# A change to a kernel

A Trainium2 kernel in raw Bass. Each change is traced through the code before it is run; then its result is given, and at the end why.

## The inputs

From the reference program:

~~~python
kernel_name = 'mk_gnn_preln_d1_gnn_r32_bc9a25'
~~~

The reference program's inputs, by name, type and shape:

~~~text
x: float32 [3125, 64]
src: int32 [53125]
dst: int32 [53125]
edge_attr_64: float32 [53125, 64]
L0_gnn_u: float32 [1, 16]
L0_gnn_W1a: float32 [128, 128]
L0_gnn_b1a: float32 [128]
L0_gnn_W1b: float32 [64, 128]
L0_gnn_b1b: float32 [64]
L0_gnn_W2a: float32 [128, 128]
L0_gnn_b2a: float32 [128]
L0_gnn_W2b: float32 [64, 128]
L0_gnn_b2b: float32 [64]
L0_gnn_Wr: float32 [64, 128]
L0_gnn_br: float32 [64]
~~~

## The kernel

This version passes the check below. Parts that the changes do not touch are left out, as marked.

~~~python
import math
from contextlib import ExitStack
import concourse.bass as bass
# ... lines 4 to 10 stand in the diff
        for fill in (128,) * 16 if kind == "O" else (TILE_A, TILE_B) * 8:
            lanes += [e + p if p < fill and e + p < E else -1 for p in range(128)]
            e += fill
    assert e >= E
    return lanes
def gnn_layer(nc, x_chunks, x, src_cols, dst, dst_blocks, dst_cols, edges_T, edges_rows, w_early, w_late, out):
    f32, i32, bf16, f32r = mybir.dt.float32, mybir.dt.int32, mybir.dt.bfloat16, mybir.dt.float32r
    ALU, ACT, AX = mybir.AluOpType, mybir.ActivationFunctionType, mybir.AxisListType
    N, D = x.shape
    HID = 128
    EP = edges_T.shape[1]
    GE, BE, K = 1024, 512, 8
    NG, NBK, NP = EP // GE, EP // BE, EP // GE // 2
# ... lines 24 to 30 stand in the diff
    UNIT, UNITS = TILE_A + TILE_B, K // 2
    assert (UNIT + NB) // 2 <= 128
# ... lines 33 to 39 stand in the diff
    KT = [K] * NG
    for v in (0, 1):
        KT[NG - 2 + v] = min(K, max(0, -(-(E_REAL - EDGE0[NP - 1] - v * GE) // 128)))
    LG = NG if KT[NG - 1] else NG - 1
    O_GROUPS = [g for g in range(LG) if ORDER[g // 2] == "O"]
    assert O_PAIRS[-1] == NP - 1 and KT[NG - 2] > 0
    PARTS = [UNITS if g in C_GROUPS else -(-KT[g] * 2 // K) for g in range(LG)]
# ... lines 47 to 53 stand in the diff
    assert window(0, 0) >= -PAD_L and max(window(i, blocks_of(i) - 1) for i in range(NP)) + 2 * WS <= N + PAD_R
    MAGIC = 1.5 * 2 ** 23
    EPS = 1e-5
    PAIRS = [5, 5, 2, 2, 2]
    PAIRED = [5, 5, 2]
    NPH, NCP = len(PAIRS), len(PAIRED)
# ... lines 60 to 69 left out
    C = [math.ceil((expected(ph) + 3.8 * math.sqrt(expected(ph))) / 128) for ph in range(NPH)]
# ... lines 71 to 73 left out
    BEGIN = [sum(C[:ph]) * NB * 128 for ph in range(NPH)]
    SLOTS = sum(C) * NB * 128
    SPILL = 2 * GE * max(PAIRS)
    RW, SW = HID + 16, HID + 2
    MARK, ONE, DEST = HID, HID + 1, HID + 2
    HW = DEST + 1
    CR = 3
    CU = UNITS * len(C_GROUPS)
    c_mean = [2 * UNITS * pairs * (UNIT / NB / 2 + 0.25) for pairs in PAIRED]
# ... lines 83 to 89 stand in the diff
    C_SLOTS = C_BEGIN[-1] + NB * C_CAP[-1] + CU * 128
    assert C_SLOTS < 2 ** 15
    XR, PR = 2, 2
    MIDDLE = 127.5
    SCALE = 256
# ... lines 95 to 100 left out
    ACT_FROM = 6
    EB, DB, WB, PB = 3, 4, 2, 4
    TPR = 12
    BUSY = 20
    RR = 4
# ... lines 106 to 116 left out
    def matmuls(v):
        kind, ph, b0, m = v
# ... lines 119 to 122 left out
    rounds = []
    after = [[] for _ in range(NG)]
    queues = [[v for v in sum_rounds if v[1] != NPH - 1], node_rounds]
    def ready(v, g):
        kind, ph = v[:2]
        return kind != "sum" or g >= END_GROUP[ph] + AFTER_PHASE[ph]
# ... lines 129 to 141 stand in the diff
        for queue in queues:
            while queue and ready(queue[0], g) and room >= matmuls(queue[0]):
                room -= matmuls(queue[0])
                after[g].append(len(rounds))
                rounds.append(queue.pop(0))
# ... lines 147 to 157 left out
    last_perm = [halves[1] for halves in perm_rounds]
    def last_touch(r):
        kind, ph, b0, m = rounds[r]
        return max([q for q in range(r) if rounds[q][0] == "sum" and rounds[q][2] < b0 + m and b0 < rounds[q][2] + rounds[q][3]],
                   default=None)
    with ExitStack() as ctx:
        def sb(name, shape, dt=f32):
            return ctx.enter_context(nc.sbuf_tensor(name, shape, dt))
# ... lines 166 to 196 left out
        stat = sb("stat", [BN, 4, NB])
        hT_all = sb("hT", [D + 1, PAD_L + N + PAD_R])
        hT = hT_all[:, PAD_L:PAD_L + N]
        xr = sb("xr", [BN, NB, D])
# ... lines 201 to 208 stand in the diff
        flag = sb("flag", [1, 1], i32)
        src_in = sb("src_in", [128, NG, K], i32)
        srcq = sb("srcq", [128, NG, K])
        mark = sb("mark", [128, NG, K])
# ... lines 213 to 220 left out
        dstb = sb("dstb", [128, DB // 2, GE], i32)
        eo = sb("eo", [128, EB, GE])
        pw = sb("pw", [128, WB, KW, HID])
        pay = sb("pay", [128, PB, K, RW])
# ... lines 225 to 231 stand in the diff
        x_lo = sb("x_lo", [TILE_A, XR, K, 128], f32r)
        perm = sb("perm", [TILE_A, PR, 4, 256], f32r)
        moved = sb("moved", [128, 2, 512])
        pwx = sb("pwx", [128, 2, KW, HW])
        near_c = sb("near_c", [128, NP, KW])
        place_one = sb("place_one", [128, 1])
# ... lines 238 to 244 stand in the diff
        picked = slot_t[:].rearrange("p k b -> p (k b)")[:, 0:NB * PK].rearrange("p (b k) -> p b k", b=NB)
        wx = sb("wx", [128, 2, PK])
        slot_x = sb("slot_x", [128, 2, PK])
        dest_x = sb("dest_x", [128, 2, PK])
# ... lines 249 to 264 left out
        pairs_dram = nc.dram_tensor("pairs_dram", (C_SLOTS, 2 * RW), f32, kind="Internal").ap()
# ... lines 266 to 278 left out
        dst_all = sb("dst_all", [128, NG * K], i32)
        bank = ctx.enter_context(nc.psum_tensor("bank", [128, 8, 512], f32))
        RANK_ALL = bank[:, 6, 0:(PK + 1) * NQ].rearrange("p (k b) -> p k b", b=NQ)
        RANK = RANK_ALL[:, 0:PK, :]
# ... lines 283 to 289 stand in the diff
            wm="weights_combined", we="combined_evacuated",
            oh="onehot_made", H="hidden_part_made", ev="hidden_part_relu", pos="slots_ready",
            rc="row_counts", rk="ranks_made", rkd="ranks_moved_on", rkf="ranks_checked",
            bc="windows_checked", bt="check_transposed", ct="counts_transposed", bd="least_count",
# ... lines 294 to 297 left out
        names.update(oha="onehot_made_by_scalar", ml="lanes_negated", sqo="distances_squared")
        S = {k: sem(v) for k, v in names.items()}
# ... lines 300 to 304 left out
        s_xe = [sem(f"paired_edges_loaded_{u}") for u in range(XR)]
        s_src, s_chk, s_dx = sem("src_loaded"), sem("check_loaded"), sem("dst_cols_loaded")
# ... lines 307 to 317 left out
        def region(ph, b, m):
            if ph >= NPH:
                p = ph - NPH
                first = C_BEGIN[p] + b * C_CAP[p]
                return pairs_dram[first:first + m * C_CAP[p], :].rearrange("(v p t) w -> p v (t w)", p=128, t=CT[p])
            first = BEGIN[ph] + b * C[ph] * 128
            return slots_dram[first:first + m * C[ph] * 128, :].rearrange("(v p t) w -> p v (t w)", p=128, t=C[ph])
        def round_tiles(r):
            kind, ph, b0, m = rounds[r]
# ... lines 327 to 332 left out
        def made(g):
            return PART0[g] + PARTS[g]
# ... lines 335 to 345 left out
        def ones_in(c):
            return 64 * (c % 2)
# ... lines 348 to 356 left out
        def _(sp):
# ... lines 358 to 389 left out
            def clear_chunks(p, piece):
# ... lines 391 to 393 left out
                sp.dma_start(per[b0:b1, C_LEAST[p]:, :].rearrange("b (p t) w -> p b (t w)", t=2),
                             zeros[0:n, :].unsqueeze(1).to_broadcast((n, b1 - b0, 4 * RW))).then_inc(s_cfill[p], 16)
# ... lines 396 to 403 left out
            sp.dma_start(hT[D:D + 1, ONES_EARLY:N].rearrange("o (a p) -> o a p", p=BN),
                         ones_row[:, 0:BN].unsqueeze(1).to_broadcast((1, (N - ONES_EARLY) // BN, BN))).then_inc(s_ones, 16)
# ... lines 406 to 409 left out
            load_edges(3)
            sp.wait_ge(S["zero"], 1)
            clear(0, 0)
# ... lines 413 to 419 stand in the diff
            clear(0, 3)
            load_edges(5)
            def load_round(r):
                kind, ph, b0, m = rounds[r]
# ... lines 424 to 472 left out
            for upto, parts in zip(OUT_AT, OUT_PARTS):
                hi = tails[upto - 1][1] + tails[upto - 1][2]
# ... lines 475 to 490 left out
        def _(pool):
            G = nc.gpsimd
            def count(t, pattern, first, down):
                return G.iota(t, pattern=pattern, base=first, channel_multiplier=down, allow_small_or_imprecise_dtypes=True)
# ... lines 495 to 500 left out
            pool.wait_ge(S["id"], 1)
            G.affine_select(out=ident[:], in_=ident[:], compare_op=ALU.not_equal, fill=1.0, base=0,
                            pattern=[[-1, 128]], channel_multiplier=1).then_inc(S["id"], 1)
            pool.wait_ge(S["id"], 2)
# ... lines 505 to 507 left out
            count(bucket_row[:], [[1, NQ]], 0, 0).then_inc(S["const"], 1)
            G.memset(all_rows[:], 1.0).then_inc(S["const"], 1)
# ... lines 510 to 512 left out
            G.memset(base[:, :, NB:NQ], float(SLOTS + SPILL)).then_inc(S["id"], 1)
            pool.wait_ge(S["id"], 3)
            G.affine_select(out=below[:], in_=below[:], compare_op=ALU.is_gt, fill=0.0, base=0,
                            pattern=[[1, 128]], channel_multiplier=-1).then_inc(S["const"], 1)
            for n in range(1, len(RUNS) - 1):
                last = lanes_from(n)
# ... lines 519 to 525 stand in the diff
            last.then_inc(S["late"], 1)
            pool.wait_ge(S["pad"], 1)
            for g in range(LG):
                if g in C_GROUPS:
                    c = C_GROUPS.index(g)
# ... lines 531 to 537 stand in the diff
                    continue
                n = O_GROUPS.index(g)
                u = n % PB
                if n == 2 * PAIRS_BEFORE_CLEAR:
                    pool.wait_ge(s_fill[0], 16 * len(CLEAR_PIECES))
                if n and n % 2 == 0 and n // 2 in STARTS:
                    pool.wait_ge(s_fill[STARTS.index(n // 2)], 16 * len(CLEAR_PIECES))
                pool.wait_ge(S["pos"], n + 1)
                pool.wait_ge(S["ev"], 1 if g == 0 else made(g))
                for k in range(KT[g]):
                    if g == 0 and k == K // 2:
                        pool.wait_ge(S["ev"], 2)
# ... lines 550 to 564 left out
        def _(dve):
            V = nc.vector
            done = [0]
            def link(ins):
                done[0] += 1
                ins.then_inc(S["v"], 1)
                dve.wait_ge(S["v"], done[0])
# ... lines 572 to 607 left out
            def ranks_a(j):
# ... lines 609 to 617 left out
                V.tensor_tensor(fours, twos_two[:, :, 0, :], twos_two[:, :, 1, :], ALU.add).then_inc(S["rc"], 1)
            def ranks_b(j):
                i = O_PAIRS[j]
                dve.wait_ge(S["rk"], j + 1)
# ... lines 622 to 628 stand in the diff
                    if n >= PB:
                        dve.wait_ge(s_sc[u], scatters_of(u, n))
                    V.tensor_copy(pay[:, u, :, MARK], mark[:, 2 * i + v, :])
                    V.tensor_copy(pos_i[:, u, :], pos[:, v * K:(v + 1) * K]).then_inc(S["pos"], 1)
# ... lines 633 to 642 left out
            def split_row(parts, row, unit, ready):
                link(V.tensor_scalar(parts[:], row, MAGIC * unit, -MAGIC * unit, ALU.add, ALU.add))
                V.tensor_tensor(parts[32:33, :], row[32:33, :], parts[32:33, :], ALU.subtract).then_inc(ready, 1)
            def late_lanes():
                dve.wait_ge(S["lane"], 2)
                link(V.tensor_scalar(lane[:, RUNS[1]:NP, :], lane[:, RUNS[1]:NP, :], 1.0 / PER_NODE, MAGIC, ALU.mult, ALU.add))
                link(V.tensor_scalar(lane[:, RUNS[1]:NP, :], lane[:, RUNS[1]:NP, :], -MAGIC, place[:], ALU.add, ALU.add))
                V.memset(one[:], 1.0)
                link(V.tensor_scalar(place_one[:], place[:], 1.0, None, ALU.add))
                V.tensor_scalar(near_c[:], lane[:], place_one[:], None, ALU.subtract)
# ... lines 653 to 659 stand in the diff
                V.tensor_scalar(slots_near, slot_no, -MIDDLE, None, ALU.add)
                V.memset(x_lo[:].bitcast(f32), 0.0)
                link(V.memset(pwx[:], 0.0))
                for s in range(2):
# ... lines 664 to 667 left out
                V.scalar_tensor_tensor(pwx[:, 1, :, ONE], place[:].to_broadcast((128, KW)), WS + SEEN - 0.5, pwx[:, 1, :, ONE], ALU.is_lt, ALU.mult
                                       ).then_inc(S["xw"], 1)
# ... lines 670 to 674 left out
            def chunk_steps(q):
# ... lines 676 to 681 left out
                link(V.scalar_tensor_tensor(steps_b, units, unit_p[0:UB, q:q + 1], steps_b, ALU.is_gt, ALU.mult))
                link(V.tensor_tensor(steps[:, q], steps_a, steps_b, ALU.add))
            def chunk_rows(r):
                kind, n, _, _ = rounds[r]
# ... lines 686 to 703 stand in the diff
                                dst_x[0:TILE_A, pair, lanes].unsqueeze(2).to_broadcast((TILE_A, K, SEEN)), ALU.is_equal)
                V.tensor_tensor(lo[:, :, edges_in(c)], staged[:, c % XR], hi[:, :, edges_in(c)].bitcast(f32), ALU.subtract).then_inc(S["xp"], 1)
            def unit_onehots(r):
                kind, c, half, _ = rounds[r]
# ... lines 708 to 713 left out
                V.tensor_tensor(perm[:, n % PR], slots_near[0:TILE_A].unsqueeze(1).to_broadcast((TILE_A, 4, 256)),
                                slot_x[0:TILE_A, c // 2 % 2, k:k + 4].unsqueeze(2).to_broadcast((TILE_A, 4, 256)), ALU.is_equal).then_inc(S["ohp"], 1)
            def take_row_counts(r):
                dve.wait_ge(S["ag"], r + 1)
                V.tensor_scalar(rows_m[:], bank[0:UNITS * NB, 4 + r % 2, 0:2], 0.5 + 2.0 ** -10, MAGIC, ALU.mult, ALU.add).then_inc(S["tk"], 1)
                dve.wait_ge(S["tk"], taken_by[r])
                V.tensor_scalar(rows_b[:], rows_m[:].unsqueeze(2).to_broadcast((UNITS * NB, 2, 128)), -MAGIC, None, ALU.add).then_inc(S["rb"], 1)
            def take_chunk_ranks(r):
                kind, n, _, _ = rounds[r]
                W = bank[:, 4 + r % 2, 0:NB * (PK + 1)].rearrange("p (b t) -> p b t", t=PK + 1)
                dve.wait_ge(S["ag"], r + 1)
                link(V.tensor_copy(c_carry[:], W[0:33, :, PK]))
                V.scalar_tensor_tensor(picked[:], W[:, :, 0:PK], -MIDDLE, eq_c[:], ALU.add, ALU.mult).then_inc(S["tk"], 1)
                dve.wait_ge(S["tk"], taken_by[r])
# ... lines 728 to 735 stand in the diff
                p = C_STARTS.index(n + 1) - 1
# ... lines 737 to 749 stand in the diff
                    dve.wait_ge(S["H"], made(O_GROUPS[n - EB]))
                for a in range(KW):
                    p = node_half(n)
                    V.tensor_scalar(eo[p, n % EB, a * HB:(a + 1) * HB], dstb[p, n % DB // 2, a * HB:(a + 1) * HB],
                                    lane[p, O_GROUPS[n] // 2, a:a + 1], None, ALU.is_equal).then_inc(S["oh"], 1)
            def hots(r):
                kind, ph, b0, m = rounds[r]
# ... lines 757 to 768 left out
            def summed(r):
                kind, ph, b0, m = rounds[r]
                return bank[0:BN, 4 + r % 2, 0:m * SW].rearrange("p (v w) -> p v w", w=SW)
            taken = set()
            def take(r):
                kind, ph, b0, m = rounds[r]
                if r in taken:
                    return
                taken.add(r)
                if kind == "perm":
                    return
                if kind == "ccount":
                    return take_row_counts(r)
                if kind == "crank":
                    return take_chunk_ranks(r)
                dve.wait_ge(S["ag"], r + 1)
                if kind == "sum":
                    if last_touch(r) is None:
                        dve.wait_ge(S["sz"], 1)
                    else:
                        dve.wait_ge(S["tk"], taken_by[last_touch(r)])
                    V.tensor_tensor(sums[:, b0:b0 + m, :], sums[:, b0:b0 + m, :], summed(r), ALU.add).then_inc(S["tk"], 1)
                elif kind == "h":
                    dve.wait_ge(s_xr, 16 * len(HALVES))
                    V.tensor_tensor(xr[:, b0:b0 + m, :], xr[:, b0:b0 + m, :], bank[0:BN, 4 + r % 2, 0:m * D].rearrange("p (b f) -> p b f", f=D),
                                    ALU.add).then_inc(S["tk"], 1)
# ... lines 795 to 829 stand in the diff
                link(V.tensor_reduce(bad[:, 3 + 2 * ph:4 + 2 * ph], region_fill[:, 0:NB], axis=AX.X, op=ALU.min))
                link(V.tensor_scalar(bad[:, 2 + 2 * ph:3 + 2 * ph], bad[:, 2 + 2 * ph:3 + 2 * ph], C[ph] * 128 + 0.5, None, ALU.is_gt))
                V.tensor_scalar(bad[:, 3 + 2 * ph:4 + 2 * ph], bad[:, 3 + 2 * ph:4 + 2 * ph], LEAST[ph] - 0.5, None, ALU.is_lt
                                ).then_inc(S["rkf"], 1)
# ... lines 834 to 838 left out
            def check_chunks(p):
# ... lines 840 to 844 left out
                link(V.tensor_scalar(bad[:, least:least + 1], bad[:, least:least + 1], SCALE * (C_LEAST[p] - 0.5), None, ALU.is_lt))
            def check_windows():
                dve.wait_ge(s_chk, 16)
                V.memset(beside_by[:, 0:1], float(1 - SEEN))
# ... lines 849 to 856 stand in the diff
            onehot(0)
            for i in range(NP):
                j = O_PAIRS.index(i) if i in O_PAIRS else None
                if i == 0:
                    link(V.tensor_scalar(mark[:], srci[:], 1.0, None, ALU.add))
                    V.memset(zeros[:, 2 * RW:], 0.0).then_inc(S["zero"], 1)
# ... lines 863 to 870 left out
                if i == 1:
# ... lines 872 to 874 left out
                    V.memset(sums[:], 0.0).then_inc(S["sz"], 1)
                    dve.wait_ge(S["const"], 4)
# ... lines 877 to 883 left out
                    chunk_steps(1)
                rounds_after(2 * i)
                if j is not None and j + 1 < len(O_PAIRS):
                    ranks_a(j + 1)
# ... lines 888 to 894 stand in the diff
                    take(r - 1)
            hots(NT0)
            take(NT0 - 1)
            dve.wait_ge(S["tk"], taken_by[NT0 - 1])
            link(V.tensor_reduce(bad[:, FIRST_BAD + 1:FIRST_BAD + 2], bad[:, 2:FIRST_BAD + 1], axis=AX.X, op=ALU.max))
            V.tensor_reduce(stat[:, 0, 0:1], sums[:, :, MARK], axis=AX.X, op=ALU.min).then_inc(S["bc"], 1)
            def take_tail(q):
# ... lines 902 to 905 left out
                V.tensor_tensor(tot[:, q % 2, 0:m, :], sums[:, b0:b0 + m, :], summed(r), ALU.add).then_inc(S["tk"], 1)
# ... lines 907 to 943 left out
            with dve.If(is_bad > 0):
# ... lines 945 to 950 left out
                for half in range(2):
# ... lines 952 to 957 left out
                    for b in range(NB):
                        last = V.tensor_copy(sums[:, b, half * 64:half * 64 + 65], slow_acc(b))
# ... lines 960 to 962 left out
                def step(ins):
# ... lines 964 to 981 left out
        def _(act):
            A = nc.scalar
            act.wait_ge(S["ones"], 1)
            A.activation(warm[:], place[0:1, :], ACT.Sqrt)
            def squares(part):
# ... lines 987 to 990 left out
                A.activation(xc[:, b0:b1, :], xc[:, b0:b1, :], ACT.Relu).then_inc(S["rx"], 1)
            def deviation(part):
                b0, b1 = X_PARTS[part]
                act.wait_ge(S["var"], part + 1)
                A.activation(stat[:, 2, b0:b1], stat[:, 1, b0:b1], ACT.Sqrt).then_inc(S["sd"], 1)
            def evacuate_hT(part):
                for a in range(parts_after[part - 1] if part else 0, parts_after[part]):
                    b0, n = hT_parts[a]
                    act.wait_ge(S["hTt"], a + 1)
                    A.copy(hT[0:D, b0 * BN:(b0 + n) * BN], bank[0:D, 4 + a % 2, 0:n * BN]).then_inc(S["hTe"], 1)
            def copy_window(g):
                act.wait_ge(S["pw"], g // 2 + 1)
                if g in C_GROUPS:
                    c = C_GROUPS.index(g)
                    if c == 0:
                        act.wait_ge(S["xw"], 1)
# ... lines 1007 to 1013 stand in the diff
                    act.wait_ge(S["H"], made(O_GROUPS[n - WB]))
                p, blocks = node_half(n), blocks_of(g // 2)
                A.copy(pw[p, n % WB, 0:blocks, :], bank[p, 7, 0:blocks * HID].rearrange("p (k h) -> p k h", h=HID)).then_inc(S["pc"], 1)
            def relu(g):
# ... lines 1018 to 1021 left out
                for half in range(PARTS[g]):
# ... lines 1023 to 1025 left out
                    A.activation(pay[:, u, k0:k1, 0:HID], bank[:, part % HIDDEN_BANKS, 0:(k1 - k0) * HID].rearrange("p (k h) -> p k h", h=HID),
                                 ACT.Relu).then_inc(S["ev"], 1)
            def onehot(n):
                g = O_GROUPS[n]
                act.wait_ge(s_dst[n % DB], 16 * (n // DB + 1))
                act.wait_ge(S["H"], made(O_GROUPS[n - EB]))
                if n == ACT_FROM:
                    act.wait_ge(S["ml"], 1)
                    act.wait_ge(S["oh"], KW * ACT_FROM)
                p = node_half(n)
                for half in range(PARTS[g]):
                    for a in range(half * KW // 2, (half + 1) * KW // 2):
                        last = A.activation(eo[p, n % EB, a * HB:(a + 1) * HB], dstb[p, n % DB // 2, a * HB:(a + 1) * HB], ACT.Square,
                                            bias=minus_lane[p, g // 2, a:a + 1])
                    last.then_inc(S["sqo"], 1)
                    act.wait_ge(S["sqo"], 2 * (n - ACT_FROM) + half + 1)
                    e = eo[p, n % EB, half * GE // 2:(half + 1) * GE // 2]
                    A.activation(e, e, ACT.Relu, scale=-1.0, bias=one[p, :]).then_inc(S["oha"], 1)
            def round_features(c):
# ... lines 1045 to 1050 stand in the diff
                if n >= 2:
                    kind, c, half, _ = rounds[unit_round[n - 2]]
                    act.wait_ge(S["H"], PART0[C_GROUPS[c]] + 2 * half + 2)
                act.wait_ge(S["ag"], r + 1)
                A.copy(moved[:, n % 2, :], bank[:, 4 + r % 2, :]).then_inc(S["ep"], 1)
            def relu_unit(c, u):
                part = PART0[C_GROUPS[c]] + u
# ... lines 1058 to 1065 stand in the diff
                A.copy(w2r[:], bank[:, 4, 128:128 + D])
                A.activation(z_bias[:], bank[:, 4, 192:193], ACT.Identity, bias=b2a)
                A.activation(v_row[:], bank[0:1, 4, 320:320 + HID], ACT.Identity, scale=-1.0)
                A.copy(wl[D:D + 1, 576:576 + D], bank[D:D + 1, 4, 256:256 + D]).then_inc(S["we"], 1)
# ... lines 1070 to 1079 left out
            evacuate_hT(1)
            copy_window(2)
            copy_window(3)
            relu(2)
# ... lines 1084 to 1101 stand in the diff
                if g == 6:
                    late_weights()
                if g in O_GROUPS and g + 1 in C_GROUPS:
                    round_features(C_GROUPS.index(g + 1))
                if g + EB in O_GROUPS and O_GROUPS.index(g + EB) >= ACT_FROM:
                    onehot(O_GROUPS.index(g + EB))
            def mean(q):
# ... lines 1109 to 1112 left out
                for v in range(m):
                    last = A.activation(sbar[:, q % 2, v, :], tot[:, q % 2, v, 0:HID], ACT.Copy, scale=cnt[:, q % 2, v, 1:2])
                last.then_inc(S["sb"], 1)
# ... lines 1116 to 1152 left out
        def _(pe):
            T = nc.tensor
            I = ident
            pe.wait_ge(S["id"], 2)
            def transpose_h(part):
                pe.wait_ge(S["h"], part + 1)
                for a in range(parts_after[part - 1] if part else 0, parts_after[part]):
# ... lines 1160 to 1162 left out
                    for v in range(n):
                        last = T.transpose(bank[0:D, 4 + a % 2, v * BN:(v + 1) * BN], h[:, b0 + v, :], I[0:BN, 0:BN])
                    last.then_inc(S["hTt"], 1)
            def project_windows(i):
# ... lines 1167 to 1175 left out
                for c in range(blocks_of(i)):
                    n0 = PAD_L + window(i, c)
                    last = T.matmul(bank[:, 7, c * HID:(c + 1) * HID], hT_all[:, n0:n0 + 2 * WS], we_in[0:D + 1, :], start=True, stop=True,
# ... lines 1179 to 1197 left out
            def ranks_before(j):
# ... lines 1199 to 1204 left out
                for f in range(PK // 4):
                    last = count_on(RANK_ALL[:, 4 * f + 4:PK + 1, :], all_rows[:], fours[:, f:f + 1, :].to_broadcast((128, PK - 4 * f - 3, NQ)))
                last.then_inc(S["rk"], 1)
            def hidden(g):
# ... lines 1209 to 1213 left out
                pe.wait_ge(S["pc"], g + 1)
                for k in range(KT[g]):
                    a, part = k * KW // K, PART0[g] + k * 2 // K
                    if k % (K // 2) == 0 and part >= HIDDEN_BANKS:
                        pe.wait_ge(S["ev"], part - HIDDEN_BANKS + 1)
                    if k % (K // KW) == 0:
# ... lines 1220 to 1226 stand in the diff
                        last.then_inc(S["H"], 1)
            def paired_hidden(c, half):
                g = C_GROUPS[c]
                if c < 2 and half == 0:
                    pe.wait_ge(s_wx[c], 16)
                if half == 0:
                    pe.wait_ge(S["pc"], g + 1)
                n = perm_no[perm_rounds[c][half]]
                pe.wait_ge(S["ep"], n + 1)
                for u in (2 * half, 2 * half + 1):
                    part = PART0[g] + u
# ... lines 1238 to 1244 stand in the diff
                kind, ph, b0, m = rounds[r]
                if r == 0:
                    pe.wait_ge(S["we"], 1)
                if r >= 2 and rounds[r - 2][0] == "perm":
                    pe.wait_ge(S["ep"], copied_by[r - 2])
# ... lines 1250 to 1252 left out
                if kind == "sum":
                    pe.wait_ge(S["oh2"], sum_no[r] + 1)
                    for v in range(m):
                        for t in range(TB[ph]):
                            n = v * TB[ph] + t
                            last = T.matmul(o[0:BN, v * SW:(v + 1) * SW], oh2[:, r % 2, n, :], rows[:, sum_no[r] % RR, n, 0:SW],
                                            start=(t == 0), stop=(t == TB[ph] - 1), skip_group_check=True)
                elif kind == "perm":
# ... lines 1261 to 1264 left out
                    for u in range(2):
                        for part in (x_hi, x_lo):
                            for t, lanes in enumerate((TILE_A, TILE_B)):
                                last = T.matmul(o[:, 256 * u:256 * u + 256], part[0:lanes, c % XR, 4 * half + 2 * u + t, :],
                                                perm[0:lanes, n % PR, 2 * u + t, :], start=(part is x_hi and t == 0), stop=(part is x_lo and t == 1),
                                                skip_group_check=True)
                elif kind == "ccount":
                    pe.wait_ge(S["eqc"], ph + 1)
                    tiles = eq_c[:].rearrange("p b (u q t) -> p q t (b u)", q=2, t=2)
                    for q in range(2):
                        for t in range(2):
                            last = T.matmul(o[0:UNITS * NB, q:q + 1], tiles[:, q, t], all_rows[:, 0:1], start=(t == 0), stop=(t == 1),
                                            skip_group_check=True)
                elif kind == "crank":
                    pe.wait_ge(S["rb"], ph + 1)
                    pe.wait_ge(S["cw"], ph + 1)
                    W = o[:, 0:NB * (PK + 1)].rearrange("p (b t) -> p b t", t=PK + 1)
# ... lines 1282 to 1285 left out
                    for q in range(2):
                        last = count_on(W, rows_b[:, q, :], steps[:, q])
                elif kind == "h":
                    for v in range(m):
                        last = T.matmul(o[0:BN, v * D:(v + 1) * D], hT_bucket[:, b0 + v, :], wrh_bias, start=True, stop=True,
                                        skip_group_check=True)
                elif kind == "z":
                    last = T.matmul(o[:, 0:m * BN].rearrange("p (b i) -> p b i", i=BN), w2a_h, hT_bucket[0:D, b0:b0 + m, :],
# ... lines 1294 to 1301 stand in the diff
                j = O_PAIRS.index(i) if i in O_PAIRS else None
                for g in (2 * i, 2 * i + 1):
                    if g >= LG:
                        continue
# ... lines 1306 to 1336 left out
            def transposes(q):
# ... lines 1338 to 1343 left out
                for v in range(m):
                    last = T.transpose(bank[:, 7, v * BN:(v + 1) * BN], sbar[:, q % 2, v, :], I[0:BN, 0:BN])
# ... lines 1346 to 1356 left out
            def outs(q):
# ... lines 1358 to 1361 left out
                for v in range(m):
                    last = T.matmul(bank[0:BN, q % 2, v * D:(v + 1) * D], z1T[:, q % 2, v * BN:(v + 1) * BN], w2r[:], start=True, stop=True,
# ... lines 1364 to 1380 left out
            with pe.If(is_bad > 0):
# ... lines 1382 to 1386 left out
                for half in range(2):
                    def slow_tile(t, first):
# ... lines 1389 to 1394 left out
                        for b in range(NB):
                            last = T.matmul(slow_acc(b), s_onehot[:, b, :], s_row[:, half * 64:half * 64 + 65], start=(first and b % 7 == 0),
# ... lines 1397 to 1412 left out
def kernel(**inputs):
# ... lines 1414 to 1419 left out
    N, D = x.shape
# ... lines 1421 to 1423 left out
    EP = lanes.size
# ... lines 1425 to 1444 left out
    host = dict(
        x_chunks=x.reshape(25, 125, D).transpose(1, 0, 2), x=x, src_cols=srcp.reshape(-1, 128).T, dst=dstp,
        dst_blocks=blocks,
        dst_cols=dstp.reshape(-1, 128).T, edges_T=edges_T, edges_rows=edges_rows, w_early=w_early, w_late=w_late)
    arrays, args = {}, []
    for name, a in host.items():
        a = np.ascontiguousarray(a)
        arrays[f"in_{name}"] = a
        args.append(nc.dram_tensor(f"in_{name}", a.shape, mybir.dt.from_np(a.dtype), kind="ExternalInput").ap())
    args.append(nc.dram_tensor("out_0", x.shape, mybir.dt.float32, kind="ExternalOutput").ap())
# ... lines 1455 to 1457 left out
~~~

## The check

Each version is built for the chip and then run in the instruction-level simulator with its race detector on. The run must end, and the outputs must be finite and agree with the reference within bounds. A version can fail by a data race, a semaphore race, a deadlock, NaN or inf, wrong values, a read of memory that it has not written, or a refusal by the build. The simulator fills memory that was never written with NaN and refuses most reads of bytes that still belong to an earlier tile.

## Change 1, to the kernel above

~~~diff
--- before.py
+++ after.py
@@ -4,7 +4,7 @@
 from concourse import mybir
 ORDER = "OOOO" + "CCO" * 4 + "CO" * 4 + "OOOO"
 TILE_A, TILE_B = 116, 115
-LEADS = dict(O=25, C=2)
+LEADS = dict(O=17, C=21)
 def lane_edges(E):
     lanes, e = [], 0
     for kind in ORDER:
@@ -24,7 +24,7 @@
     E_REAL = 53125
     NB, BN = 25, 125
     NQ, PK = NB + 1, 2 * K
-    WS, HB = 64, 256
+    WS, HB = 64, 512
     KW = GE // HB
     PER_NODE = 17
     assert N * PER_NODE == E_REAL and NP == len(ORDER)
@@ -33,7 +33,7 @@
     O_PAIRS = [i for i in range(NP) if ORDER[i] == "O"]
     C_PAIRS = [i for i in range(NP) if ORDER[i] == "C"]
     C_GROUPS = [2 * i + v for i in C_PAIRS for v in (0, 1)]
-    BLOCK = [HB if kind == "O" else UNIT for kind in ORDER]
+    BLOCK = [HB if kind == "O" else 2 * UNIT for kind in ORDER]
     LEAD = [LEADS[kind] for kind in ORDER]
     EDGE0 = [2 * KW * sum(BLOCK[:i]) for i in range(NP + 1)]
     RUNS = [i for i in range(NP) if i == 0 or ORDER[i] != ORDER[i - 1]] + [NP]
@@ -47,7 +47,7 @@
     PART0 = [sum(PARTS[:g]) for g in range(LG + 1)]
     def window(i, c):
         return round((EDGE0[i] + c * BLOCK[i]) / PER_NODE) - LEAD[i]
-    PAD_L, PAD_R = 32, 96
+    PAD_L, PAD_R = 32, 112
     SEEN = WS - 2
     def blocks_of(i):
         return -(-KT[2 * i] * KW // K)
@@ -83,7 +83,7 @@
     c_dev = [math.sqrt(2 * UNITS * pairs * (UNIT / NB / 4 + 0.0625)) for pairs in PAIRED]
     CT = [math.ceil((c_mean[p] + 3.8 * c_dev[p]) / 128) for p in range(NCP)]
     C_CAP = [tiles * 128 for tiles in CT]
-    C_BEGIN = [CR * UNITS * 128 + NB * sum(C_CAP[:p]) for p in range(NCP)]
+    C_BEGIN = [UNITS * 128 + NB * sum(C_CAP[:p]) for p in range(NCP)]
     C_ROOM = [min(C_CAP[p], 32 * math.ceil((C_CAP[p] - c_mean[p] + 4.5 * c_dev[p]) / 32)) for p in range(NCP)]
     C_LEAST = [C_CAP[p] - C_ROOM[p] for p in range(NCP)]
     assert all(0 < room <= 256 for room in C_ROOM)
@@ -129,13 +129,15 @@
     room = 0
     for g in range(LG):
         kinds = "".join("C" if v in C_GROUPS else "O" for v in (max(g - 1, 0), g))
-        if g // 2 + 1 in C_PAIRS:
-            after[g].append(len(rounds))
-            rounds.append(("crank" if g % 2 else "ccount", C_PAIRS.index(g // 2 + 1), 0, 0))
         if g in C_GROUPS:
             for half in range(2):
                 after[g].append(len(rounds))
                 rounds.append(("perm", C_GROUPS.index(g), half, 0))
+        for n, i in enumerate(C_PAIRS):
+            for kind, step in (("ccount", max(6, 2 * i - 3)), ("crank", max(7, 2 * i - 2))):
+                if step == g:
+                    after[g].append(len(rounds))
+                    rounds.append((kind, n, 0, 0))
         if g < ROUNDS_FROM:
             continue
         room = min(MOST, room + (SHARES[kinds] if g >= FULL_FROM else EARLY_SHARE))
@@ -201,8 +203,8 @@
         lane = sb("lane", [128, NP, KW])
         minus_lane = sb("minus_lane", [128, NP, KW])
         one = sb("one", [128, 1])
-        cols_in = sb("cols_in", [NBK, 2, HB], i32)
-        col_stat = sb("col_stat", [NBK, 2, 2])
+        cols_in = sb("cols_in", [NBK, HB], i32)
+        col_stat = sb("col_stat", [NBK, 2])
         beside_by = sb("beside_by", [1, 4])
         beside_most = sb("beside_most", [1, 4])
         bad = sb("bad", [1, FIRST_BAD + 4])
@@ -225,7 +227,7 @@
         rows = sb("rows", [128, RR, TPR, RW])
         oh2 = sb("oh2", [128, 2, TPR, BN])
         flat_oh2 = oh2[:].rearrange("p r t i -> p (r t i)")
-        beside = flat_oh2[0:1, 0:16 * NP].rearrange("p (m v a e) -> p m v a e", m=2, v=2, a=2)
+        beside = flat_oh2[0:1, 0:4 * NP * KW].rearrange("p (m v e) -> p m v e", m=2, v=2)
         slot_no = flat_oh2[:, 0:256]
         staged = xs[0:TILE_A].rearrange("p b f -> p (b f)")[:, 0:XR * K * D].rearrange("p (r k f) -> p r k f", r=XR, f=D)
         x_hi = sb("x_hi", [TILE_A, XR, K, 128], f32r)
@@ -238,7 +240,8 @@
         dst_x = sb("dst_x", [128, 2, PK])
         pay2 = sb("pay2", [128, CR, UNITS, 2 * RW])
         pos_c = sb("pos_c", [128, CR, UNITS], i32)
-        spare = sb("spare", [128, CR, UNITS])
+        spare = sb("spare", [128, UNITS])
+        unit_first = sb("unit_first", [128, PK])
         src_b = sb("src_b", [128, PK], bf16)
         bucket_bt = sb("bucket_bt", [128, NB, PK], bf16)
         eq_c = sb("eq_c", [128, NB, PK], bf16)
@@ -283,7 +286,7 @@
         marks_near, marks_all, buckets_near, slots_near = bank[:, 3, 0:BN], bank[:, 3, 0:128], bank[:, 3, 128:128 + NQ], bank[:, 3, 256:512]
         HIDDEN_BANKS, Z_BANKS = 3, (2, 6)
         names = dict(
-            hp="hT_margins_zeroed", sz="sums_zeroed", eqc="chunk_buckets_compared", rb="chunk_rows_counted", cw="chunk_rows_moved_on", xhi="features_rounded", xp="features_ready", ohp="unit_onehots_made", ep="moved_copied", xw="paired_weights_set",  posc="chunk_rows_ready", late="chunk_constants_made", zero="zeros_made", pad="row_ends_set", id="identity_made", const="constants_made", v="vector_step",
+            hp="hT_margins_zeroed", sz="sums_zeroed", eqc="chunk_buckets_compared", rb="chunk_rows_counted", cw="chunk_rows_moved_on", xhi="features_rounded", xp="features_ready", ohp="unit_onehots_made", ep="moved_copied", xw="paired_weights_set",  late="chunk_constants_made", zero="zeros_made", pad="row_ends_set", id="identity_made", const="constants_made", v="vector_step",
             xc="x_centered", sq="squares", var="variance_made", sd="deviation", rx="relu_of_centered", h="h_made",
             hTt="h_transposed", hTe="hT_evacuated",
             lane="lanes_made", ones="ones_row_set", pw="window_projected", pc="window_copied",
@@ -413,7 +416,7 @@
             sp.dma_start(wl[:], w_late).then_inc(s_w[1], 16)
             load_dst(4)
             clear(0, 1)
-            sp.dma_start(cols_in[:].rearrange("p a e -> p (a e)"), dst_blocks).then_inc(s_chk, 16)
+            sp.dma_start(cols_in[:], dst_blocks).then_inc(s_chk, 16)
             load_edges(4)
             clear(0, 2)
             load_dst(5)
@@ -519,7 +522,8 @@
             last.then_inc(S["lane"], 1)
             count(marks[:], [[1, 128]], 1, 0).then_inc(S["const"], 1)
             count(slot_no.rearrange("p (h s) -> p h s", h=2), [[1, 2], [2, 128]], 0, 0)
-            count(spare[:], [[128 * UNITS, CR], [128, UNITS]], 0, 1)
+            count(spare[:], [[128, UNITS]], 0, 1)
+            count(unit_first[:], [[0, 2], [128, UNITS], [0, 2]], 0, 0)
             count(unit_row[:], [[1, K + 1], [0, 2]], 0, 0)
             for p in range(NCP):
                 last = count(c_first[:, p, :], [[C_CAP[p], NB]], C_BEGIN[p], 0)
@@ -531,7 +535,7 @@
                     u = c % CR
                     if c % 2 == 0 and c // 2 in C_STARTS:
                         pool.wait_ge(s_cfill[C_STARTS.index(c // 2)], 16 * len(CLEAR_PIECES))
-                    pool.wait_ge(S["posc"], c + 1)
+                    pool.wait_ge(S["ev"], made(g))
                     for k in range(UNITS):
                         pool.indirect_dma_start(out=pairs_dram[:, :], out_offset=bass.IndirectOffsetOnAxis(ap=pos_c[:, u, k:k + 1], axis=0),
                                                 in_=pay2[:, u, k, :], in_offset=None, bounds_check=None).then_inc(s_sc2[u], 16)
@@ -622,7 +626,6 @@
                 link(V.tensor_tensor(slot_t[:], RANK, eq_all[:, j % 2], ALU.mult))
                 link(V.tensor_copy(row_carry[:], RANK_ALL[0:33, PK, :]))
                 link(V.tensor_reduce(pos[:], slot_t[:], axis=AX.X, op=ALU.add))
-                places_due()
                 for v in (0, 1):
                     n = 2 * j + v
                     u = n % PB
@@ -653,7 +656,7 @@
                 V.tensor_scalar(minus_lane[:], lane[:], -1.0, None, ALU.mult).then_inc(S["ml"], 1)
             def chunk_marks():
                 dve.wait_ge(S["late"], 1)
-                V.memset(pay2[:].rearrange("p r u (h w) -> p (r u h) w", w=RW)[:, :, HW:RW], 0.0)
+                V.memset(pay2[:].rearrange("p r u (h w) -> p (r u h) w", w=RW)[:, :, SW:RW], 0.0)
                 V.tensor_copy(bucket_bt[:], bucket_row[:, 0:NB].unsqueeze(2).to_broadcast((128, NB, PK)))
                 link(V.tensor_scalar(c_first[:], c_first[:], float(SCALE), None, ALU.mult))
                 split_row(c_parts, c_first[:, 0, :], 2 * SCALE * SCALE, S["cw"])
@@ -686,18 +689,17 @@
                 i = C_PAIRS[n]
                 if n == 0:
                     dve.wait_ge(s_dx, 16)
-                V.tensor_tensor(dst_x[:, n % 2, :].rearrange("p (v c t) -> p v c t", v=2, t=2),
-                                dst_all[:, 2 * K * i:2 * K * i + PK].rearrange("p (v c t) -> p v c t", v=2, t=2),
-                                near_c[:, i, :].unsqueeze(1).unsqueeze(3).to_broadcast((128, 2, KW, 2)), ALU.subtract)
+                V.tensor_tensor(dst_x[:, n % 2, :].rearrange("p (v c t) -> p v c t", v=2, c=KW),
+                                dst_all[:, 2 * K * i:2 * K * i + PK].rearrange("p (v c t) -> p v c t", v=2, c=KW),
+                                near_c[:, i, :].unsqueeze(1).unsqueeze(3).to_broadcast((128, 2, KW, K // KW)), ALU.subtract)
                 link(V.tensor_copy(src_b[:], srcq[:, 2 * i:2 * i + 2, :].rearrange("p g k -> p (g k)")))
                 V.tensor_tensor(eq_c[:], src_b[:].unsqueeze(1).to_broadcast((128, NB, PK)), bucket_bt[:], ALU.is_equal).then_inc(S["eqc"], 1)
             def features(c):
-                g, e, pair = C_GROUPS[c], ones_in(c), c // 2 % 2
+                e, pair = ones_in(c), c // 2 % 2
                 lanes = slice(K * (c % 2), K * (c % 2) + K)
                 hi, lo = x_hi[:, c % XR], x_lo[:, c % XR]
                 dve.wait_ge(S["xhi"], c + 1)
                 dest = dest_x[0:TILE_A, pair, lanes]
-                V.tensor_copy(hi[:, :, e + SEEN], mark[0:TILE_A, g, :])
                 link(V.tensor_copy(hi[:, :, e + SEEN + 1], dest))
                 V.tensor_tensor(lo[:, :, e + SEEN + 1], dest, hi[:, :, e + SEEN + 1].bitcast(f32), ALU.subtract)
                 V.tensor_tensor(hi[:, :, e:e + SEEN], marks_all[0:TILE_A, e:e + SEEN].unsqueeze(1).to_broadcast((TILE_A, K, SEEN)),
@@ -728,8 +730,7 @@
                 link(V.tensor_reduce(wx[:, 0, :], picked[:].rearrange("p b t -> p t b"), axis=AX.X, op=ALU.add))
                 link(V.tensor_scalar(wx[:, 1, :], wx[:, 0, :], MAGIC * SCALE, -MAGIC * SCALE, ALU.add, ALU.add))
                 link(V.tensor_tensor(slot_x[:, n % 2, :], wx[:, 0, :], wx[:, 1, :], ALU.subtract))
-                link(V.scalar_tensor_tensor(dest_x[:, n % 2, :], slot_x[:, n % 2, :], SCALE / 2.0, wx[:, 1, :], ALU.mult, ALU.add))
-                V.tensor_scalar(dest_x[:, n % 2, :], dest_x[:, n % 2, :], 1.0 / SCALE, MIDDLE / 2, ALU.mult, ALU.add)
+                V.scalar_tensor_tensor(dest_x[:, n % 2, :], wx[:, 1, :], 1.0 / SCALE, unit_first[:], ALU.mult, ALU.subtract)
                 if n + 1 not in C_STARTS:
                     split_row(c_parts, c_carry[:], 2 * SCALE * SCALE, S["cw"])
                     return
@@ -737,13 +738,6 @@
                 check_chunks(p)
                 if p + 1 < NCP:
                     split_row(c_parts, c_first[:, p + 1, :], 2 * SCALE * SCALE, S["cw"])
-            def chunk_places(c):
-                dve.wait_ge(S["ev"], made(C_GROUPS[c]))
-                V.tensor_tensor(pos_c[:, c % CR, :], pay2[:, c % CR, :, DEST], spare[:, c % CR, :], ALU.max).then_inc(S["posc"], 1)
-            due = []
-            def places_due():
-                while due:
-                    chunk_places(due.pop(0))
             def onehot(n):
                 dve.wait_ge(s_dst[n % DB], 16 * (n // DB + 1))
                 if n >= EB:
@@ -795,35 +789,29 @@
                 elif kind == "z":
                     V.tensor_scalar(zh[:, b0 * BN:(b0 + m) * BN], bank[:, 4 + r % 2, 0:m * BN], z_bias[:], None, ALU.add).then_inc(S["tk"], 1)
                 else:
-                    seen = bank[0:1, 4 + r % 2, 0:4 * NBK].rearrange("p (m a i v h) -> p m a v i h", m=2, a=2, v=2, h=2)
-                    first = lane[0:1, :, :].rearrange("p i (h a) -> p a i h", a=2)
-                    for a in range(2):
-                        for v in range(2):
-                            near = first[:, a]
-                            V.tensor_tensor(beside[:, 0, v, a, :].rearrange("p (i h) -> p i h", h=2), seen[:, 0, a, v], near, ALU.subtract)
-                            last = V.tensor_tensor(beside[:, 1, v, a, :].rearrange("p (i h) -> p i h", h=2), near, seen[:, 1, a, v], ALU.subtract)
+                    seen = bank[0:1, 4 + r % 2, 0:2 * NBK].rearrange("p (m i v c) -> p m v i c", m=2, v=2, c=KW)
+                    near = lane[0:1, :, :]
+                    for v in range(2):
+                        V.tensor_tensor(beside[:, 0, v, :].rearrange("p (i c) -> p i c", c=KW), seen[:, 0, v], near, ALU.subtract)
+                        last = V.tensor_tensor(beside[:, 1, v, :].rearrange("p (i c) -> p i c", c=KW), near, seen[:, 1, v], ALU.subtract)
                     last.then_inc(S["tk"], 1)
                     dve.wait_ge(S["tk"], taken_by[r])
                     for v in (0, 1):
                         for c in range(-(-KT[NG - 2 + v] * KW // K), KW):
-                            link(V.memset(beside[:, :, v, c % 2, 2 * (NP - 1) + c // 2], -4.0 * N))
-                    link(V.tensor_reduce(beside_most[:], beside.rearrange("p m v a e -> p (m v) (a e)"), axis=AX.X, op=ALU.max))
+                            link(V.memset(beside[:, :, v, KW * (NP - 1) + c], -4.0 * N))
+                    link(V.tensor_reduce(beside_most[:], beside.rearrange("p m v e -> p (m v) e"), axis=AX.X, op=ALU.max))
                     link(V.tensor_tensor(beside_most[:], beside_most[:], beside_by[:], ALU.add))
                     link(V.tensor_reduce(bad[:, 0:1], beside_most[:], axis=AX.X, op=ALU.max))
                     link(V.tensor_scalar(bad[:, 0:1], bad[:, 0:1], 0.5, None, ALU.is_gt))
             def rounds_after(g):
                 for r in after[g]:
+                    if rounds[r][0] == "ccount" and r >= 1:
+                        take(r - 1)
                     hots(r)
-                    if rounds[r][0] != "perm" or r in last_perm:
-                        places_due()
                     if r >= 1:
                         take(r - 1)
-                    if r in last_perm:
-                        due.append(last_perm.index(r))
                 if after[g] and rounds[after[g][-1]][0] in ("ccount", "crank"):
                     take(after[g][-1])
-                if g in O_GROUPS:
-                    places_due()
             def check_ranks(ph):
                 link(V.tensor_tensor(region_fill[:], row_carry[0:1, :], base[:, ph, :], ALU.subtract))
                 link(V.tensor_reduce(bad[:, 2 + 2 * ph:3 + 2 * ph], region_fill[:, 0:NB], axis=AX.X, op=ALU.max))
@@ -849,8 +837,8 @@
                 V.memset(beside_by[:, 1:2], float(1 - WS - SEEN))
                 V.memset(beside_by[:, 2:3], 0.0)
                 V.memset(beside_by[:, 3:4], float(WS))
-                V.tensor_reduce(col_stat[:, 0, :], cols_in[:], axis=AX.X, op=ALU.max)
-                V.tensor_reduce(col_stat[:, 1, :], cols_in[:], axis=AX.X, op=ALU.min).then_inc(S["bc"], 1)
+                V.tensor_reduce(col_stat[:, 0:1], cols_in[:], axis=AX.X, op=ALU.max)
+                V.tensor_reduce(col_stat[:, 1:2], cols_in[:], axis=AX.X, op=ALU.min).then_inc(S["bc"], 1)
             dve.wait_ge(S["const"], 2)
             link(V.tensor_copy(buckets_near, bucket_row[:]))
             ranks_a(0)
@@ -888,7 +876,6 @@
                 if j is not None and 2 * j + 2 < ACT_FROM:
                     onehot(2 * j + 2)
                 rounds_after(2 * i + 1)
-            places_due()
             for r in left_over:
                 hots(r)
                 if r >= 1:
@@ -1007,7 +994,7 @@
                     if c >= 2:
                         act.wait_ge(S["H"], made(C_GROUPS[c - 2]))
                     p = slice(ones_in(c), ones_in(c) + SEEN)
-                    A.copy(pwx[p, c % 2, :, 0:HID], bank[p, 7, :].rearrange("p (k h) -> p k h", h=HID)).then_inc(S["pc"], 1)
+                    A.copy(pwx[p, c % 2, :, 0:HID], bank[p, 7, 0:KW * HID].rearrange("p (k h) -> p k h", h=HID)).then_inc(S["pc"], 1)
                     return
                 n = O_GROUPS.index(g)
                 if n >= WB:
@@ -1045,6 +1032,7 @@
                 act.wait_ge(s_xe[c % XR], 16 * (c // XR + 1))
                 if c >= XR:
                     act.wait_ge(S["ag"], last_perm[c - XR] + 1)
+                A.copy(x_hi[:, c % XR, :, ones_in(c) + SEEN], mark[0:TILE_A, C_GROUPS[c], :])
                 A.copy(x_hi[:, c % XR, :, edges_in(c)], staged[:, c % XR]).then_inc(S["xhi"], 1)
             def copy_moved(r):
                 n = perm_no[r]
@@ -1058,8 +1046,10 @@
                 if u == 0 and c >= CR:
                     act.wait_ge(s_sc2[c % CR], chunk_scatters_of(c % CR, c))
                 act.wait_ge(S["H"], part + 1)
-                A.activation(pay2[:, c % CR, u, :].rearrange("p (h w) -> p h w", w=RW)[:, :, 0:HW],
-                             bank[:, part % HIDDEN_BANKS, 0:2 * HW].rearrange("p (h w) -> p h w", w=HW), ACT.Relu).then_inc(S["ev"], 1)
+                A.activation(pay2[:, c % CR, u, :].rearrange("p (h w) -> p h w", w=RW)[:, :, 0:SW],
+                             bank[:, part % HIDDEN_BANKS, 0:2 * HW].rearrange("p (h w) -> p h w", w=HW)[:, :, 0:SW], ACT.Relu)
+                A.activation(pos_c[:, c % CR, u:u + 1], bank[:, part % HIDDEN_BANKS, DEST:DEST + 1], ACT.Identity, bias=spare[:, u:u + 1]
+                             ).then_inc(S["ev"], 1)
             def late_weights():
                 act.wait_ge(S["wm"], 1)
                 A.copy(wc[:], bank[:, 4, 0:HID])
@@ -1084,18 +1074,22 @@
             squares(2)
             deviation(2)
             copy_window(4)
+            def own_windows_next(g):
+                return g + 2 in C_GROUPS
             for g in range(3, LG):
                 if g in C_GROUPS:
                     c = C_GROUPS.index(g)
                     if g + 1 in C_GROUPS:
                         round_features(c + 1)
+                    if not own_windows_next(g):
+                        copy_window(g + 2)
                     for r in perm_rounds[c]:
                         copy_moved(r)
                     for u in range(UNITS):
                         relu_unit(c, u)
                 else:
                     relu(g)
-                if g + 2 < LG:
+                if g + 2 < LG and (g in O_GROUPS or own_windows_next(g)):
                     copy_window(g + 2)
                 if g == 5:
                     evacuate_hT(2)
@@ -1220,7 +1214,7 @@
                         if n < ACT_FROM:
                             pe.wait_ge(S["oh"], KW * n + a + 1)
                         else:
-                            pe.wait_ge(S["oha"], 2 * (n - ACT_FROM) + a // 2 + 1)
+                            pe.wait_ge(S["oha"], 2 * (n - ACT_FROM) + 2 * a // KW + 1)
                     last = T.matmul(bank[:, part % HIDDEN_BANKS, (k % 4) * HID:(k % 4 + 1) * HID], eo[:, u, k * 128:(k + 1) * 128],
                                     pw[:, n % WB, a, :], start=True, stop=True, skip_group_check=True)
                     if k % (K // 2) == K // 2 - 1 or k == KT[g] - 1:
@@ -1238,7 +1232,7 @@
                     pe.wait_ge(S["ev"], part - HIDDEN_BANKS + 1)
                     for side in range(2):
                         first = 256 * (u % 2) + 128 * side
-                        last = T.matmul(bank[:, part % HIDDEN_BANKS, side * HW:(side + 1) * HW], moved[:, n % 2, first:first + 128], pwx[:, c % 2, u, :],
+                        last = T.matmul(bank[:, part % HIDDEN_BANKS, side * HW:(side + 1) * HW], moved[:, n % 2, first:first + 128], pwx[:, c % 2, u * KW // UNITS, :],
                                         start=True, stop=True, skip_group_check=True)
                     last.then_inc(S["H"], 1)
             def sum_round(r):
@@ -1294,8 +1288,8 @@
                                     start=True, stop=True, skip_group_check=True)
                 else:
                     pe.wait_ge(S["bc"], 1)
-                    for a in range(4):
-                        last = T.transpose(o[0:1, a * NBK:(a + 1) * NBK], col_stat[:, a // 2, a % 2:a % 2 + 1], I[0:NBK, 0:NBK])
+                    for a in range(2):
+                        last = T.transpose(o[0:1, a * NBK:(a + 1) * NBK], col_stat[:, a:a + 1], I[0:NBK, 0:NBK])
                 last.then_inc(S["ag"], 1)
             ranks_before(0)
             for i in range(NP):
~~~

### Trace

1. The hunks, in diff order.
 - LEADS, HB=512 (so KW=2), C `BLOCK` of 462 and PAD_R=112: window geometry.
 - `C_BEGIN`: base drops from CR·512 to 512 rows of `pairs_dram`.
 - Round list: perm rounds first, then ccount/crank at computed steps.
 - `cols_in`, `col_stat`, `beside`: one block per row.
 - `spare` loses its CR axis; `unit_first` is new.
 - `posc` is removed; Pool waits on `ev` instead.
 - `pay2` zeroing starts at SW.
 - `dst_x` view, `dest_x` formula, and mark column moved from Vector to Scalar.
 - `chunk_places`, `due` and `places_due` are removed; `rounds_after` takes r-1 before a ccount.
 - Scalar: `relu_unit` writes `pay2` and `pos_c`; `copy_window` comes earlier for some C groups.
 - Tensor: `oha` index, `pwx` index, two transposes.

2. Geometry. ORDER has 28 pairs, 16 O and 12 C. EDGE0 steps are 2·2·512=2048 and 2·2·462=1848, so EDGE0[27]=15·2048+12·1848=52896. That leaves 229 edges: KT[54]=2, KT[55]=0, LG=55. The last window is round(52896/17)-17=3095, and 3095+128=3223 ≤ 3125+112=3237. The first is -17 ≥ -32. Both asserts hold.

3. Does the window check still index correctly? NBK=56·1024/512=112, so a transpose of [112,1] fits its identity. Block number is 4i+2v+c, and `(m i v c)` with 2·112=224 columns matches. `beside` takes 4·28·2=224 elements. The memset for KT[54]=2 marks c=1 of v=0; KT[55]=0 marks both of v=1. `cols_in` keeps 512 elements per row. This closes.

4. `oha`: `2 * a // KW` gives 0 and 1 for a=0,1. Scalar's `range(half * KW // 2, (half + 1) * KW // 2)` makes one 512-wide square per half, and the Relu covers the same 512. Group 54 has PARTS=1 and asks only for a=0. Matched.

5. C windows: `u * KW // UNITS` gives 0,0,1,1, and `dst_x` repeats each near value over K//KW=4 tiles, two units of two tiles. Consistent.

6. Round order. C pairs begin 4,5,7,8. Steps: pair 4 at g=6 and 7, pair 5 at 7 and 8, pair 7 at 11 and 12, pair 8 at 13 and 14. At g=7, crank 0 precedes ccount 1. Could ccount 1 overwrite `eq_c` before crank 0 has used it? `if rounds[r][0] == "ccount" and r >= 1: take(r - 1)` runs first; that take waits `ag`, so Tensor's reads are over, and the multiply by `eq_c` is issued earlier with `link` steps following. `slot_x[n % 2]`: crank 2 writes slot 0 at g=12, after perms of groups 8 and 9; crank 3 writes slot 1 at g=14, after 10 and 11. No overwrite.

7. Mark column. `A.copy(x_hi[... ones_in(c) + SEEN], mark...)` is followed by the copy that raises `xhi`. The Trainium skill gives Scalar a strict FIFO. `mark` is written through `link` at i=0; Scalar later waits on `H`, reached through Vector's `oh` increments issued after it. Reuse waits `last_perm[c - XR] + 1`. The column has a writer before its read.

8. `pay2`: Scalar writes 0:130 of each half, and the memset covers 130:144. Every column is written. `late` is awaited before the memset and `xw` follows it, and Scalar waits `xw` at c=0; that also covers `spare`.

9. The new address. Formerly dest was slot/2 + wx1/256, and `chunk_places` took max with `spare`. Now dest is wx1/256 - 128u, and Scalar adds `spare` = p+128u, giving wx1/256 + p. For side 0, slot=2p, so the filled rows equal the old ones. `unit_first` pattern `[[0, 2], [128, UNITS], [0, 2]]` gives lane (v,u,t) the value 128u, matching. The lowest is 512-384=128, never negative. An empty row receives DEST 0, hence p+128u in 0..511, below C_BEGIN=512. Values are right.

10. Reuse of `pos_c` and `pay2`: at u=0, c≥3, Scalar waits `s_sc2[c % CR]`. Pool's `ev >= made(g)` counts all four units, with the increment on the instruction that writes `pos_c`. Removal of `posc` is covered.

11. Where does an empty row land for different chunks? Before, `count(spare[:], [[128 * UNITS, CR], ...])` gave chunks c, c+1, c+2 separate ranges 0..511, 512..1023, 1024..1535, and c+3 could be issued only after c's scatters, through the wait in step 10 or its predecessor. Now `count(spare[:], [[128, UNITS]], 0, 1)` gives every chunk 0..511. Are there empty rows? A unit of 231 edges over 25 buckets fills at least 116 rows and typically about (231+12)/2≈122 of 128. So rows near 122..127 of unit 0 are written by chunk 0 and by chunk 1 alike.

12. Does anything order those writes? Pool for c=0 issues four `indirect_dma_start` on `s_sc2[0]`; for c=1 it waits `ev >= made(9)` and issues on `s_sc2[1]`. `ev` says Scalar wrote the payload; nothing there waits `s_sc2[0]`. Scalar first waits `s_sc2[0]` for c=3. `s_cfill` concerns clears. Could the shared queue order them? The Trainium skill's DMA page says two DMAs through one engine are not ordered and only the completion semaphore is. So rows such as 125 of `pairs_dram` get two unordered writes. The rows hold padding that no `region` reads, so values are unharmed; the fault would be the race itself.

13. Earlier `copy_window(g + 2)`, for example group 12 during g=10: it waits `pw` of pair 6 and H of group 6. Where Tensor projects pair 6 is in the omitted lines, so a cycle is neither shown nor excluded.

14. Forecast. Arithmetic, windows and one-engine orders hold. The one fault standing on printed lines is step 12: consecutive chunk scatters write the same spare rows with no wait between them. Its weak side is whether the detector follows scattered rows in DRAM by index; if it ignores them, outputs remain right. A data race is the likeliest result.

Verdict before the run: it fails with a data race (chance of passing: 42 in 100).

### Result

The version failed with a data race.

~~~text
RaceCondition: Single-core race (core 0)
WRITE(pairs_dram) without proper synchronization with prior op WRITE(pairs_dram) that updates chunk_rows_scattered_0 to 16, but this WRITE only waited on chunk_rows_scattered_0 >= 0. Both are SDMA packets (numbered per (queue, engine) ring, over the whole run, in the order their producers registered them): prior is packet #64 on SWDGE queue 0 (qPoolDynamic) engine 14; current is packet #68 on SWDGE queue 0 (qPoolDynamic) engine 14: same ring (engine 14), but no packet from #64 up to (not including) #68 carries DMB or WB, and a bit on the later packet itself orders nothing before it. Remedy: DM [cut]
Prior Instruction I-759 :  PL DMACopy out=[dt.float32@pairs_dram_set:[[288, 28800], [1, 288]]] in=[dt.float32@pay2_set:[[3456, 128], [1, 288]], dt.int32@pos_c_set:[[12, 128], [1, 1]], R[Pool_last_index_757]] queue=qPoolDynamic mode=Copy oob_is_err=True cce_op=AluOpType.bypass single_packet=False ant_dge_precooked=False  update:S[chunk_rows_scattered_0]+=16
Current Instruction I-772 :  PL DMACopy out=[dt.float32@pairs_dram_set:[[288, 28800], [1, 288]]] in=[dt.float32@pay2_set+1152:[[3456, 128], [1, 288]], dt.int32@pos_c_set+4:[[12, 128], [1, 1]], R[Pool_last_index_770]] queue=qPoolDynamic mode=Copy oob_is_err=True cce_op=AluOpType.bypass single_packet=False ant_dge_precooked=False  update:S[chunk_rows_scattered_1]+=16
~~~

## Trying a fix

Steps 11 and 12 found this fault. I-759 writes `pairs_dram` for chunk 0, signalling chunk_rows_scattered_0; I-772 writes for chunk 1, from `pay2_set+1152`, having waited only for >= 0. Packets #64 and #68 share spare rows. The message is cut after "DM". Each chunk slot needs its own spare range, subtracted again from real addresses.

~~~diff
--- before.py
+++ after.py
@@ -84,5 +84,5 @@
     CT = [math.ceil((c_mean[p] + 3.8 * c_dev[p]) / 128) for p in range(NCP)]
     C_CAP = [tiles * 128 for tiles in CT]
-    C_BEGIN = [UNITS * 128 + NB * sum(C_CAP[:p]) for p in range(NCP)]
+    C_BEGIN = [CR * UNITS * 128 + NB * sum(C_CAP[:p]) for p in range(NCP)]
     C_ROOM = [min(C_CAP[p], 32 * math.ceil((C_CAP[p] - c_mean[p] + 4.5 * c_dev[p]) / 32)) for p in range(NCP)]
     C_LEAST = [C_CAP[p] - C_ROOM[p] for p in range(NCP)]
@@ -241,6 +241,6 @@
         pay2 = sb("pay2", [128, CR, UNITS, 2 * RW])
         pos_c = sb("pos_c", [128, CR, UNITS], i32)
-        spare = sb("spare", [128, UNITS])
-        unit_first = sb("unit_first", [128, PK])
+        spare = sb("spare", [128, CR, UNITS])
+        unit_first = sb("unit_first", [128, CR * PK])
         src_b = sb("src_b", [128, PK], bf16)
         bucket_bt = sb("bucket_bt", [128, NB, PK], bf16)
@@ -523,6 +523,7 @@
             count(marks[:], [[1, 128]], 1, 0).then_inc(S["const"], 1)
             count(slot_no.rearrange("p (h s) -> p h s", h=2), [[1, 2], [2, 128]], 0, 0)
-            count(spare[:], [[128, UNITS]], 0, 1)
-            count(unit_first[:], [[0, 2], [128, UNITS], [0, 2]], 0, 0)
+            count(spare[:], [[128 * UNITS, CR], [128, UNITS]], 0, 1)
+            for turn in range(2):
+                count(unit_first[:, turn * CR * K:(turn + 1) * CR * K], [[128 * UNITS, CR], [128, UNITS], [0, 2]], 0, 0)
             count(unit_row[:], [[1, K + 1], [0, 2]], 0, 0)
             for p in range(NCP):
@@ -731,5 +732,5 @@
                 link(V.tensor_scalar(wx[:, 1, :], wx[:, 0, :], MAGIC * SCALE, -MAGIC * SCALE, ALU.add, ALU.add))
                 link(V.tensor_tensor(slot_x[:, n % 2, :], wx[:, 0, :], wx[:, 1, :], ALU.subtract))
-                V.scalar_tensor_tensor(dest_x[:, n % 2, :], wx[:, 1, :], 1.0 / SCALE, unit_first[:], ALU.mult, ALU.subtract)
+                V.scalar_tensor_tensor(dest_x[:, n % 2, :], wx[:, 1, :], 1.0 / SCALE, unit_first[:, n % CR * PK:(n % CR + 1) * PK], ALU.mult, ALU.subtract)
                 if n + 1 not in C_STARTS:
                     split_row(c_parts, c_carry[:], 2 * SCALE * SCALE, S["cw"])
@@ -1049,5 +1050,5 @@
                 A.activation(pay2[:, c % CR, u, :].rearrange("p (h w) -> p h w", w=RW)[:, :, 0:SW],
                              bank[:, part % HIDDEN_BANKS, 0:2 * HW].rearrange("p (h w) -> p h w", w=HW)[:, :, 0:SW], ACT.Relu)
-                A.activation(pos_c[:, c % CR, u:u + 1], bank[:, part % HIDDEN_BANKS, DEST:DEST + 1], ACT.Identity, bias=spare[:, u:u + 1]
+                A.activation(pos_c[:, c % CR, u:u + 1], bank[:, part % HIDDEN_BANKS, DEST:DEST + 1], ACT.Identity, bias=spare[:, c % CR, u:u + 1]
                              ).then_inc(S["ev"], 1)
             def late_weights():
~~~

Chunks c, c+1 and c+2 now use rows 0..511, 512..1023 and 1024..1535, all below `C_BEGIN`; chunk c+3 follows the wait on `s_sc2[c % CR]`. The 48 lanes of `unit_first` hold six chunks, so pair n reads the offsets of chunks 2n and 2n+1, and real addresses stay the same, at least 1536-1408=128 before the bias. SBUF grows by 160 bytes per partition. The chief risk is a later fault that the early race hid. Chance of passing: 77 in 100.

The patched version passed the check.

The run reported no race in the simulator, on the paths that it executed with these inputs; it was not run on a chip. The patch cures the fault and keeps the chunk scatters' overlap; it gives up the smaller `spare` and `C_BEGIN`, 1024 rows of `pairs_dram`. "Packets #64 and #68 share spare rows" is an inference, since the message prints no row. The hunks were tested only together, and no other printed place shows the slip.

## Why change 1 failed

The deciding rule is in the message and in the Trainium skill's DMA page alike: one ring does not by itself order two DMAs' writes; here the later scatter was issued without a wait on the earlier scatter's full semaphore.

Before the change, the CR axis of `spare` kept neighbouring chunks in different ranges, and chunks that share a range are three apart.

On a chip the writes would be unordered too, but `region`, the printed reader, starts at `C_BEGIN`, so whichever padding lands does no harm (not run).

The trace in hindsight. The forecast was right. Step 12 decided it: the scatters of chunks 0 and 1 have no wait between them. Step 11 gave the shared rows 0 to 511. Both hold.

Step 14's doubt whether the detector follows scattered rows is settled: it reported this pair, and the patched version, whose scatters still name the whole `pairs_dram`, passed. Step 13 rested on left-out lines; the patched version keeps the earlier `copy_window` and ran to its end in the simulator. Step 11's 122 filled rows is an estimate that the message neither confirms nor refutes.

To carry over. When a per-slot scratch or dump area for scatters is shrunk to one shared area, check that something, such as a wait on the earlier scatter's completion semaphore, orders every two DMAs that can write the same bytes of it, since one queue or ring does not by itself order their writes.
